# A change to a kernel

A Trainium2 kernel in raw Bass. Each change is traced through the code before it is run; then its result is given, and at the end why.

## The inputs

From the reference program:

~~~python
kernel_name = 'mk_adj_preln_d1_adj_128_a03a24'
_drawn_inputs = setup_inputs
def setup_inputs(seed: int = 0):
    np.random.seed(seed)
    _w = jnp.asarray
    def _rec_inputs():
        import jax
        import jax.numpy as jnp
        _gk = jax.random.key(seed)
        x = -0.000929 + 1 * jax.random.normal(jax.random.fold_in(_gk, 1), (8192, 128), jnp.float32)
        _a = jax.random.bernoulli(jax.random.fold_in(_gk, 2), 0.000976562, (8192, 8192))
        _a = jnp.logical_or(_a, jnp.eye(8192, dtype=bool))
        _af = _a.astype(jnp.float32)
        _af = _af * jax.random.uniform(jax.random.fold_in(_gk, 3), (8192, 8192), jnp.float32, 0.05, 1e+09)
        adj = _af
        return x, adj
    x, adj = _rec_inputs()
    def _L0_gnn_setup():
        import jax, jax.numpy as jnp
        import numpy as np
        N, F_IN, F_OUT, H = (8192, 128, 128, 4)
        NEG = -1000000000.0
        key = jax.random.key(seed)
        k1, k2, k3, k4, k5 = jax.random.split(key, 5)
        x = jax.random.normal(k1, (N, F_IN), dtype=jnp.float32)
        edge = jax.random.uniform(k2, (N, N)) < 0.05
        mask = jnp.where(edge, 0.0, NEG).astype(jnp.float32)
        def xavier(k, shape, fan_in, fan_out):
            lim = float(np.sqrt(6.0 / (fan_in + fan_out)))
            return jax.random.uniform(k, shape, minval=-lim, maxval=lim, dtype=jnp.float32)
        W = xavier(k3, (H, F_IN, F_OUT), F_IN, F_OUT)
        a_src = xavier(k4, (H, F_OUT), F_OUT, 1)
        a_tgt = xavier(k5, (H, F_OUT), F_OUT, 1)
        return {'x': x, 'mask': mask, 'W': W, 'a_src': a_src, 'a_tgt': a_tgt}
    _L0_gnn_all = _L0_gnn_setup()
    _L0_gnn_in = {k: v for k, v in _L0_gnn_all.items() if k in ('W', 'a_src', 'a_tgt', )}
    del _L0_gnn_all
    return {
        "x": x,
        "adj": adj,
        "L0_gnn_W": _L0_gnn_in["W"],
        "L0_gnn_a_src": _L0_gnn_in["a_src"],
        "L0_gnn_a_tgt": _L0_gnn_in["a_tgt"],
    }
def setup_inputs(seed=0):
    import zlib
    import numpy as np
    out = dict(_drawn_inputs(seed))
    spreads = {}
    factors = {}
    for name, (base, spread) in spreads.items():
        noise = np.random.default_rng([zlib.crc32(name.encode()), seed]).standard_normal(out[name].shape)
        drawn = base * np.exp(spread * noise) if base else spread * noise
        out[name] = jnp.asarray(drawn.astype(out[name].dtype))
    for name, factor in factors.items():
        out[name] = (out[name] * factor).astype(out[name].dtype)
    return out
~~~

## The kernel

This version passes the check below. Parts that the changes do not touch are left out, as marked.

~~~python
from contextlib import ExitStack
import concourse.bass as bass
from concourse import mybir
P = 128
F32 = mybir.dt.float32
I32 = mybir.dt.int32
U32 = mybir.dt.uint32
ALU = mybir.AluOpType
ACT = mybir.ActivationFunctionType
AX = mybir.AxisListType
EPS = 1e-5
SLOPE = 0.2
KAPPA = 2.0 ** -5
GAP = 16.5 / KAPPA
UNDERFLOW = 105.0
ROUNDING = 2.0 ** -22
class Arena:
    def __init__(self, tensor, start=0):
        self.tensor, self.at = tensor, start
    def take(self, dims, dt=F32):
        words = 1
        for d in dims:
            words *= d
        assert self.at + words <= self.tensor.shape[1], (self.at, words)
        v = self.tensor[:, self.at:self.at + words]
        self.at += words
        if dt != F32:
            v = v.bitcast(dt)
        names = "abcd"[:len(dims)]
        if len(dims) > 1:
            v = v.rearrange("p (" + " ".join(names) + ") -> p " + " ".join(names),
                            **{n: d for n, d in zip(names, dims)})
        return v
def gat_kernel(nc, x, adj, W, a_src, a_tgt, out):
    N, F = x.shape
    H, _, O = W.shape
    NT = N // P
    CH = 8
    NC = NT // CH
    assert F == P and O == P and H * O == 512 and NT % (2 * CH) == 0
    with ExitStack() as ctx:
        def sb(name, shape, dt=F32):
            return ctx.enter_context(nc.sbuf_tensor(name, shape, dt))
        c = dict(N=N, F=F, H=H, O=O, NT=NT, CH=CH, NC=NC)
        c["w_sb"] = sb("w_sb", [P, H, O])
        c["wst"] = sb("wst", [P, 2 * H])
        c["ident"] = sb("ident", [P, P])
        c["ones"] = sb("ones", [P, P])
# ... lines 49 to 52 left out
        c["arena"] = sb("arena", [P, 52200])
# ... lines 54 to 57 left out
        c["psum"] = [ctx.enter_context(nc.psum_tensor(f"ps{b}", [P, 1024], F32)) for b in range(4)]
        peaked_path(nc, ctx, c, W, a_src, a_tgt)
        dense_path(nc, ctx, c)
def peaked_path(nc, ctx, c, W, a_src, a_tgt):
    N, F, H, O, NT = (c[k] for k in ("N", "F", "H", "O", "NT"))
    w_sb, wst, ident, ones, mean, rstd, nmr, flag = (
        c[k] for k in ("w_sb", "wst", "ident", "ones", "mean", "rstd", "nmr", "flag"))
    x_t, out_t, adj_r = (c[k] for k in ("x_t", "out_t", "adj_r"))
    NP = 4
    PT = NT // NP
    G = 8
    RT = NT // G
    RC = RT * P
    NQ = 3
    WIDE = NQ * P
    FULL = NT // NQ
    STRIPS = FULL + 1
    BODY = 3
    RING = 12
    AHEAD = RING - G
    LEAD = 3
    CHUNKS = NQ * G
    assert FULL * NQ + 1 == NT and FULL % BODY == 0 and BODY * G % RING == 0
    F1 = F + 1
    def sem(name):
        return ctx.enter_context(nc.semaphore(name))
    sums = nc.dram_tensor("sums", [N + P, F], F32).ap()
    sums_t = sums.rearrange("(t p) f -> p t f", p=P)
    sums_rows = sums.rearrange("(p t) f -> p (t f)", p=P)
    ZERO = (N + P) // P * F // 13
    A = Arena(c["arena"])
# ... lines 89 to 95 left out
    first = A.take([1])
# ... lines 97 to 110 left out
    bad = A.take([4])
    tot = A.take([NT])
    wsq = A.take([2 * H])
    flag_f = A.take([1])
    half = A.take([NT])
    var = A.take([NT])
    B = Arena(c["arena"], S0 + (RING - 1) * RT * WIDE)
    a_bc = B.take([2, H, O])
    a_w = B.take([2, H, O])
    stats = B.take([NT, 6])
    assert B.at <= S0 + RING * RT * WIDE
    D = Arena(c["arena"], S0)
    BT = 4
    agg = D.take([NT, F])
    stage = D.take([2, RC])
    x_rows = D.take([2, RT, F])
    v = D.take([2 * RT // BT, BT, H, O])
    e = D.take([2, 2, H, O])
    s2 = D.take([2, BT, 2, O])
    s1 = D.take([2 * RT // BT, BT, O])
    osb = D.take([2, RT, O])
    assert D.at <= S0 + RING * RT * WIDE
    turned_ps = [c["psum"][b][:, :].rearrange("p (t i) -> p t i", i=P) for b in range(2)]
    cells_ps = c["psum"][2]
    idx_ps = c["psum"][3][:, 0:NQ * P].rearrange("p (q i) -> p q i", i=P)
    sum_ps = c["psum"][3][:, 512:512 + NQ * F1].rearrange("p (q f) -> p q f", f=F1)
    proj_ps = [c["psum"][b] for b in range(2)]
    agg_ps = [c["psum"][2 + b] for b in range(2)]
    s_w = sem("weights_landed")
    s_x = [sem(f"x{i}_landed") for i in range(NP)]
    s_ones = sem("ones_set")
    s_ident = sem("ident_set")
    s_zero = sem("zero_set")
    s_const = sem("constants_set")
# ... lines 145 to 151 left out
    f_turn = sem("chunk_turned")
# ... lines 153 to 169 left out
    f_target = sem("target_rows")
# ... lines 171 to 173 left out
    t_agg = [sem(f"sums{k}_landed") for k in range(G)]
    t_turn = sem("tail_sums_turned")
    t_stage = sem("tail_sums_staged")
    t_x = [sem(f"x_rows{b}_landed") for b in range(2)]
    t_p = sem("tail_projected")
    t_v = sem("tail_v")
    t_e = sem("tail_exp")
    t_u = sem("tail_exp_below_one")
    t_m = sem("tail_elu")
    t_s2 = sem("tail_two_heads")
    t_s1 = sem("tail_head_sum")
    t_o = sem("tail_rows")
    t_out = [sem(f"tail_stored{b}") for b in range(2)]
    g_d = sem("check_vector")
    g_n = sem("check_norms")
    g_b = sem("check_turned")
    def number(g, i):
        return g * BODY + i
    def former_of(g, i):
        return (g, i - 1) if i else (g - 1, BODY - 1)
    def latter_of(g, i):
        return (g, i + 1) if i + 1 < BODY else (g + 1, 0)
    def known(g):
        return isinstance(g, int)
    def first_strip(g, i):
        return known(g) and number(g, i) == 0
    def last_strip(g, i):
        return known(g) and number(g, i) == FULL
    def subs(g, i):
        return 1 if last_strip(g, i) else NQ
    def strips_of(engine, body):
        for i in range(BODY):
            body(0, i)
        with engine.Fori(1, FULL // BODY - 1) as g:
            for i in range(BODY):
                body(g, i)
        for i in range(BODY):
            body(FULL // BODY - 1, i)
        body(FULL // BODY, 0)
    def slot(i, r):
        return (i * G + r) % RING
    def landed(g, i, r):
        return g * (16 * BODY * G // RING) + 16 * ((i * G + r) // RING + 1)
    def piece(i, r, nq):
        return ring[:, slot(i, r), 0:RT * nq * P].rearrange("p (t j) -> p t j", t=RT)
    def acc_of(nq):
        return acc[:, 0:RT * nq * P].rearrange("p (t j) -> p t j", t=RT)
    def order(nq):
        if nq == 1:
            return [(r, 0) for r in range(G)]
        return [(r, q) for q in range(nq) for r in range(LEAD)] + [(r, q) for r in range(LEAD, G) for q in range(nq)]
    def at(Q, n):
        return Q * CHUNKS + n
    def turned_before(Q, r):
        old = r - AHEAD if r >= AHEAD else r - AHEAD + G
        last = max(n for n, (rr, _) in enumerate(order(NQ)) if rr == old)
        return at(Q - (1 if r >= AHEAD else 2), last + 1)
    def added_before(engine, g, i):
        if not known(g) or number(g, i) > 1:
            engine.wait_ge(f_added, (number(g, i) - 1) * (NQ * 16))
    def tail_of(engine, body):
        with engine.Fori(0, G // 2 - 1) as kk:
            body(kk, True)
        body(G // 2 - 1, False)
    IDX_AT, SUM_AT, COPY_AT = 11, 16, 18
    NB = 2 * RT // BT
    STORED = 16 * (RT // BT)
    CHECKS = 20
    with nc.Block() as block:
        @block.sync
        def _(sp):
            sp.dma_start(w_sb[:, :, :], W.rearrange("h f o -> f h o")).then_inc(s_w, 16)
            sp.dma_start(a_bc[:, 0], a_src.partition_broadcast(P)).then_inc(s_w, 16)
            sp.dma_start(a_bc[:, 1], a_tgt.partition_broadcast(P)).then_inc(s_w, 16)
            for i in range(NP):
                sp.dma_start(h[:, i * PT:(i + 1) * PT, 0:F], x_t[:, i * PT:(i + 1) * PT, :]).then_inc(s_x[i], 16)
            sp.wait_ge(s_zero, 1)
            sp.dma_start(sums_rows, zero.unsqueeze(1).to_broadcast([P, 13, ZERO])).then_inc(s_cleared, 16)
            def strip(g, i):
                nq, Q = subs(g, i), number(g, i)
                for r in range(G):
                    if not (known(g) and Q * G + r < RING):
                        sp.wait_ge(f_turn, turned_before(Q, r))
                    elif slot(i, r) == RING - 1:
                        sp.wait_ge(s_set, 3)
                        sp.wait_ge(s_stat, 1)
                    cols = bass.ds(Q * WIDE, nq * P)
                    sp.dma_start(piece(i, r, nq), adj_r[r, :, :, cols]).then_inc(f_in[slot(i, r)], 16)
            strips_of(sp, strip)
            sp.wait_ge(f_turn, NT * G)
            for q in range(2):
                sp.dma_start(x_rows[:, q], x_t[:, q * RT:(q + 1) * RT, :]).then_inc(t_x[q], 16)
            sp.wait_ge(f_added, NT * 16)
            for k in range(G):
                sp.dma_start(agg[:, k * RT:(k + 1) * RT, :], sums_t[:, k * RT:(k + 1) * RT, :]).then_inc(t_agg[k], 16)
            def tail(kk, more):
                for q in range(2):
                    for b in range(RT // BT):
                        sp.wait_ge(t_o, (kk * 2 + q) * (RT // BT) + b + 1)
                        sp.dma_start(out_t[:, bass.ds((kk * 2 + q) * RT + b * BT, BT), :],
                                     osb[:, q, b * BT:(b + 1) * BT]).then_inc(t_out[q], 16)
                    if more:
                        sp.dma_start(x_rows[:, q], x_t[:, bass.ds((kk * 2 + q + 2) * RT, RT), :]).then_inc(t_x[q], 16)
            tail_of(sp, tail)
            for q in range(2):
                sp.wait_ge(t_out[q], STORED * (G // 2 + 1))
        @block.gpsimd
        def _(pool):
            pool.memset(zero, 0.0).then_inc(s_zero, 1)
            pool.memset(ones[:, :], 1.0).then_inc(s_ones, 1)
            pool.wait_ge(s_ones, 1)
            pool.affine_select(ident[:, :], ones[:, :], pattern=[[-1, P]], compare_op=ALU.is_equal,
                               fill=0.0, base=0, channel_multiplier=1).then_inc(s_ident, 1)
            pool.iota(place, [[1, RT], [RT, P]], 0, 0, allow_small_or_imprecise_dtypes=True)
            pool.iota(range_at, [[RC, G]], 0, 0, allow_small_or_imprecise_dtypes=True)
            pool.iota(first, [[0, 1]], -P // 2, 1, allow_small_or_imprecise_dtypes=True)
            pool.iota(dummy, [[0, 1]], N, 1, allow_small_or_imprecise_dtypes=True).then_inc(s_const, 1)
            pool.sem_inc(f_kept, BODY)
            pool.sem_inc(t_s1, 2)
            pool.sem_inc(t_out[0], STORED)
            pool.sem_inc(t_out[1], STORED)
            def former(g, i):
                nq, Q = subs(g, i), number(g, i)
                pool.wait_ge(f_exp, at(Q, nq * G) + 2)
                pool.tensor_copy(hist[:, bass.ds(Q * NQ, nq), :], cert[:, i, 0:nq, :]).then_inc(f_kept, 1)
                pool.wait_ge(f_rows, Q + 1)
                pool.wait_ge(f_target, Q + 1)
                for q in range(nq):
                    if not (first_strip(g, i) and q == 0):
                        pool.wait_ge(f_added, (Q * NQ + q) * 16)
                    pool.sem_inc(w_pool, 1)
                    pool.indirect_dma_start(sums, bass.IndirectOffsetOnAxis(target[:, i, q:q + 1], 0), rows[:, i, q, 0:F],
                                            None, compute_op=ALU.add).then_inc(f_added, 16)
            def strip(g, i):
                if not first_strip(g, i):
                    former(*former_of(g, i))
            pool.wait_ge(s_cleared, 16)
            strips_of(pool, strip)
            former(FULL // BODY, 0)
            def tail(kk, more):
                for b in range(NB):
                    n = kk * NB + b
                    pool.wait_ge(t_m, (n + 1) * (BT // 2) + 2)
                    pool.wait_ge(t_s1, n + 1)
                    pool.tensor_tensor(s2[:, b % 2], v[:, b, :, 0:2, :], v[:, b, :, 2:4, :], ALU.add).then_inc(t_s2, 1)
                    pool.wait_ge(t_s2, n + NB + 1)
                    pool.tensor_tensor(s1[:, b], s2[:, b % 2, :, 0, :], s2[:, b % 2, :, 1, :], ALU.add).then_inc(t_s1, 1)
            tail_of(pool, tail)
        @block.tensor
        def _(pe):
            def turn_maxima(g, i, q):
                nq, s = subs(g, i), number(g, i) * NQ + q
                pe.wait_ge(f_max, s + 1)
                if not (first_strip(g, i) and q == 0):
                    pe.wait_ge(f_up, s)
                for u in range(RT):
                    mm = pe.transpose(cells_ps[:, u * P:(u + 1) * P], acc_of(nq)[:, u, q * P:(q + 1) * P], ident[:, :])
                mm.then_inc(f_mt, 1)
            def turn_idx(g, i):
                pe.wait_ge(f_idx, number(g, i) + 1)
                for q in range(subs(g, i)):
                    mm = pe.transpose(idx_ps[:, q, :], idx[:, i, q:q + 1].to_broadcast([P, P]), ident[:, :])
                mm.then_inc(f_idt, 1)
            def sum_same(g, i):
                Q = number(g, i)
                pe.wait_ge(f_same, Q + 1)
                if not first_strip(g, i):
                    pe.wait_ge(f_rows, Q)
                for q in range(subs(g, i)):
                    mm = pe.matmul(sum_ps[:, q, :], same[:, q, :],
                                   h[:, bass.ds(Q * NQ + q, 1), :].rearrange("p t f -> p (t f)"),
                                   start=True, stop=True)
                mm.then_inc(f_sum, 1)
            def strip(g, i):
                nq, Q = subs(g, i), number(g, i)
                chunks = order(nq)
                turn_maxima(g, i, 0)
                for n, (r, q) in enumerate(chunks):
                    if nq > 1 and n % LEAD == 0 and 0 < n // LEAD < nq:
                        turn_maxima(g, i, n // LEAD)
                    pe.wait_ge(f_exp, at(Q, n) + 1)
                    if q == 0:
                        pe.wait_ge(f_in[slot(i, r)], landed(g, i, r))
                    for m in range(RT):
                        mm = pe.transpose(turned_ps[n % 2][:, m, :], piece(i, r, nq)[:, m, q * P:(q + 1) * P], ident[:, :])
                    mm.then_inc(f_turn, 1)
                    if not first_strip(g, i):
                        if n == min(IDX_AT, nq * G - 3):
                            turn_idx(*former_of(g, i))
                        if n == min(SUM_AT, nq * G - 1):
                            sum_same(*former_of(g, i))
            def turn_sums(k):
                pe.wait_ge(t_agg[k], 16)
                for m in range(RT):
                    mm = pe.transpose(agg_ps[k % 2][:, m * P:(m + 1) * P], agg[:, k * RT + m, :], ident[:, :])
                mm.then_inc(t_turn, 1)
            def tail(k):
                pe.wait_ge(t_stage, k + 1)
                for m in range(0, RT, 2):
                    pe.wait_ge(t_v, (k * RT + m) // 2 + 1)
                    for i in range(2):
                        mm = pe.matmul(proj_ps[m // 2 % 2][:, i * H * O:(i + 1) * H * O],
                                       stage[:, k % 2, (m + i) * P:(m + i + 1) * P],
                                       w_sb[:, :, :].rearrange("f h o -> f (h o)"), start=True, stop=True)
                    mm.then_inc(t_p, 1)
                if k + 2 < G:
                    turn_sums(k + 2)
            pe.wait_ge(s_ident, 1)
            pe.wait_ge(f_h, NT)
            strips_of(pe, strip)
            turn_idx(FULL // BODY, 0)
            sum_same(FULL // BODY, 0)
            pe.wait_ge(f_exp, NT * G + 2)
            pe.wait_ge(g_d, 1)
            pe.matmul(proj_ps[1][:, 512:512 + 2 * H], ones[:, :], wsq[:, :], start=True, stop=True).then_inc(g_n, 1)
            pe.wait_ge(g_d, CHECKS - 2)
            pe.transpose(proj_ps[1][0:1, 0:P], bad[:, 0:1], ident[:, :]).then_inc(g_b, 1)
            pe.wait_ge(f_rows, STRIPS)
            pe.wait_ge(f_target, STRIPS)
            turn_sums(0)
            turn_sums(1)
            pe.wait_ge(g_d, CHECKS)
            for k in range(G):
                tail(k)
        @block.scalar
        def _(act):
            def strip(g, i):
                nq, Q = subs(g, i), number(g, i)
                seen = set()
                for n, (r, q) in enumerate(order(nq)):
                    if q not in seen:
                        seen.add(q)
                        act.wait_ge(f_nb, Q * NQ + q + 1)
                    act.wait_ge(f_turn, at(Q, n) + 1)
                    act.activation(turned_ps[n % 2], turned_ps[n % 2], ACT.Exp, scale=KAPPA, bias=cert[:, i, q, G:G + 1],
                                   accum_out=cert[:, i, q, r:r + 1]).then_inc(f_exp, 1)
                    if not first_strip(g, i) and n == min(COPY_AT, nq * G - 1):
                        copy_sum(*former_of(g, i))
            def copy_sum(g, i):
                nq = subs(g, i)
                act.wait_ge(f_sum, number(g, i) + 1)
                added_before(act, g, i)
                act.copy(rows[:, i, 0:nq, :], sum_ps[:, 0:nq, :]).then_inc(f_rows, 1)
            def stage_sums(k, q):
                act.wait_ge(t_turn, k + 1)
                act.copy(stage[:, q, :], agg_ps[q][:, :]).then_inc(t_stage, 1)
            def tail(kk, more):
                for w in range(RT):
                    n = kk * RT + w
                    act.wait_ge(t_v, n + 3)
                    act.wait_ge(t_m, n + 1)
                    act.activation(e[:, w % 2], v[:, 2 * w // BT, 2 * w % BT:2 * w % BT + 2], ACT.Exp).then_inc(t_e, 1)
                    act.wait_ge(t_e, n + 1)
                    act.activation(e[:, w % 2], e[:, w % 2], ACT.Relu, scale=-1.0, bias=1.0).then_inc(t_u, 1)
                    if more and w % (RT // 2) == RT // 2 - 1:
                        stage_sums(kk * 2 + w // (RT // 2) + 2, w // (RT // 2))
            act.sem_inc(f_exp, 2)
            act.wait_ge(s_const, 1)
            act.activation(h[:, :, F], first.to_broadcast([P, NT]), ACT.Exp, scale=-1.0).then_inc(s_weight, 1)
            act.wait_ge(s_stat, 3)
            act.activation(half[:, :], var[:, :], ACT.Sqrt).then_inc(s_sqrt, 1)
            act.wait_ge(s_stat, 5)
            with act.Fori(0, NT) as t:
                tile = h[:, bass.ds(t, 1), 0:F].rearrange("p t f -> p (t f)")
                act.activation(tile, tile, ACT.Relu, scale=rstd[:, bass.ds(t, 1)],
                               bias=nmr[:, bass.ds(t, 1)]).then_inc(f_h, 1)
            strips_of(act, strip)
            copy_sum(FULL // BODY, 0)
            stage_sums(0, 0)
            stage_sums(1, 1)
            tail_of(act, tail)
        @block.vector
        def _(dve):
            def piece_max(g, i, r):
                nq, Q = subs(g, i), number(g, i)
                if r == 1:
                    dve.wait_ge(f_in[slot(i, 0)], landed(g, i, 0))
                    dve.wait_ge(f_in[slot(i, 1)], landed(g, i, 1))
                    dve.tensor_tensor(acc_of(nq), piece(i, 0, nq), piece(i, 1, nq), ALU.max).then_inc(f_acc, 1)
                else:
                    dve.wait_ge(f_in[slot(i, r)], landed(g, i, r))
                    dve.wait_ge(f_acc, Q * (G - 2) + r - 1)
                    dve.tensor_tensor(acc_of(nq), acc_of(nq), piece(i, r, nq), ALU.max).then_inc(f_acc, 1)
            def last_max(g, i, q):
                nq, Q = subs(g, i), number(g, i)
                cols = slice(q * P, (q + 1) * P)
                if q == 0:
                    dve.wait_ge(f_in[slot(i, G - 1)], landed(g, i, G - 1))
                    dve.wait_ge(f_acc, (Q + 1) * (G - 2))
                dve.tensor_tensor(acc_of(nq)[:, :, cols], acc_of(nq)[:, :, cols], piece(i, G - 1, nq)[:, :, cols],
                                  ALU.max).then_inc(f_max, 1)
            def column_max(g, i, q):
                Q = number(g, i)
                s = Q * NQ + q
                dve.wait_ge(f_mt, s + 1)
                dve.tensor_reduce(cmx[:, i, q:q + 1], cells_ps[:, :], AX.X, ALU.max).then_inc(f_mx, 1)
                if q == 0:
                    dve.wait_ge(f_kept, Q + 1)
                dve.wait_ge(f_mx, s + 1)
                dve.tensor_scalar(cert[:, i, q, G:G + 1], cmx[:, i, q:q + 1], -KAPPA, None, ALU.mult).then_inc(f_nb, 1)
                dve.scalar_tensor_tensor(cells_ps[:, :], cells_ps[:, :], cmx[:, i, q:q + 1], place,
                                         ALU.is_equal, ALU.mult, accum_out=in_range[:, i, q:q + 1]).then_inc(f_up, 1)
            def find_rows(g, i):
                nq, Q = subs(g, i), number(g, i)
                dve.wait_ge(f_exp, at(Q, nq * G) + 2)
                dve.scalar_tensor_tensor(junk[:, 0:nq, :], cert[:, i, 0:nq, 0:G], 0.5,
                                         range_at.unsqueeze(1).to_broadcast([P, nq, G]),
                                         ALU.is_ge, ALU.mult).then_inc(f_hit, 1)
                dve.wait_ge(f_hit, Q + 1)
                dve.tensor_reduce(base[:, 0:nq], junk[:, 0:nq, :], AX.X, ALU.add).then_inc(f_base, 1)
                dve.wait_ge(f_base, Q + 1)
                dve.wait_ge(f_up, Q * NQ + nq)
                dve.tensor_tensor(found[:, 0:nq], base[:, 0:nq], in_range[:, i, 0:nq], ALU.add).then_inc(f_found, 1)
                dve.wait_ge(f_found, Q + 1)
                dve.tensor_scalar(idx[:, i, 0:nq], found[:, 0:nq], N - 1.0, None, ALU.min).then_inc(f_idx, 1)
            def find_same(g, i):
                nq, Q = subs(g, i), number(g, i)
                dve.wait_ge(f_idt, Q + 1)
                if not first_strip(g, i):
                    dve.wait_ge(f_sum, Q)
                dve.tensor_tensor(same[:, 0:nq, :], idx_ps[:, 0:nq, :],
                                  idx[:, i, 0:nq].unsqueeze(2).to_broadcast([P, nq, P]), ALU.is_equal).then_inc(f_same, 1)
            def find_target(g, i):
                nq, Q = subs(g, i), number(g, i)
                dve.wait_ge(f_rows, Q + 1)
                dve.tensor_scalar(later[:, 0:nq], rows[:, i, 0:nq, F], first, dummy, ALU.is_ge, ALU.mult).then_inc(f_later, 1)
                added_before(dve, g, i)
                dve.wait_ge(f_later, Q + 1)
                dve.tensor_tensor(target[:, i, 0:nq], later[:, 0:nq], idx[:, i, 0:nq], ALU.max).then_inc(f_target, 1)
            def strip(g, i):
                nq = subs(g, i)
                after, before = latter_of(g, i), former_of(g, i)
                last_max(g, i, 0)
                for q in range(nq):
                    if q + 1 < nq:
                        last_max(g, i, q + 1)
                    column_max(g, i, q)
                if not last_strip(g, i):
                    piece_max(*after, 1)
                if not first_strip(g, i):
                    find_rows(*before)
                if not last_strip(g, i):
                    piece_max(*after, 2)
                if not first_strip(g, i):
                    find_same(*before)
                if not last_strip(g, i):
                    piece_max(*after, 3)
                    piece_max(*after, 4)
                if not first_strip(g, i):
                    find_target(*before)
                if not last_strip(g, i):
                    piece_max(*after, 5)
                    piece_max(*after, 6)
            def tail(kk, more, first=False):
                def elu(w):
                    dve.wait_ge(t_u, kk * RT + w + 1)
                    at = 2 * (w % RT)
                    tiles = v[:, at // BT, at % BT:at % BT + 2].rearrange("p t h o -> p (t h o)")
                    dve.scalar_tensor_tensor(tiles, e[:, w % 2].rearrange("p t h o -> p (t h o)"), -1.0, tiles,
                                             ALU.mult, ALU.max).then_inc(t_m, 1)
                def finish(m):
                    back = 1 if m < 0 else 0
                    b = m // BT + back * NB
                    q, at = b * BT // RT, b * BT % RT
                    dve.wait_ge(t_s1, (kk - back) * NB + b + 3)
                    dve.wait_ge(t_x[q], (kk - back + 1) * 16)
                    dve.wait_ge(t_out[q], (kk - back + 1) * STORED)
                    dve.scalar_tensor_tensor(osb[:, q, at:at + BT, :], s1[:, b], 1.0 / H,
                                             x_rows[:, q, at:at + BT, :], ALU.mult, ALU.add).then_inc(t_o, 1)
                for w in range(RT):
                    n = kk * RT + w
                    m = 2 * w
                    if m % BT == 0 and not (first and m < 3 * BT):
                        finish(m - 3 * BT)
                    dve.wait_ge(t_p, n + 1)
                    if m % BT == 0:
                        dve.wait_ge(t_s2, kk * NB + m // BT + 1)
                    dve.tensor_tensor(v[:, m // BT, m % BT:m % BT + 2],
                                      h[:, bass.ds(2 * n, 2), 0:F].unsqueeze(2).to_broadcast([P, 2, H, O]),
                                      proj_ps[w % 2].rearrange("p (t h o) -> p t h o", t=2, h=H), ALU.add).then_inc(t_v, 1)
                    if w > 1 or not first:
                        elu(w - 2)
                if not more:
                    elu(RT - 2)
                    elu(RT - 1)
                    for b in range(NB - 3, NB):
                        finish(b * BT)
            dve.sem_inc(t_v, 2)
            dve.sem_inc(t_m, 2)
            dve.sem_inc(t_s2, NB)
            for i in range(NP):
                dve.wait_ge(s_x[i], 16)
                for t in range(i * PT, (i + 1) * PT):
# ... lines 567 to 571 left out
            dve.tensor_tensor(half, me, mo, ALU.subtract)
            dve.tensor_tensor(var, qe, qo, ALU.add).then_inc(s_stat, 1)
            dve.wait_ge(s_stat, 1)
            dve.tensor_scalar(mean[:, :], mean[:, :], 0.5, None, ALU.mult)
            dve.tensor_scalar(var, var, 1.0 / F, EPS, ALU.mult, ALU.add)
            dve.scalar_tensor_tensor(half, half, 0.25, half, ALU.mult, ALU.mult).then_inc(s_stat, 1)
            dve.wait_ge(s_stat, 2)
            dve.tensor_tensor(var, var, half, ALU.add).then_inc(s_stat, 1)
            dve.wait_ge(s_const, 1)
            dve.wait_ge(s_weight, 1)
            dve.tensor_scalar(first, h[:, 0, F:F1], 2.5, None, ALU.mult).then_inc(s_first, 1)
            dve.wait_ge(s_w, 48)
            for k in range(2):
                ins = dve.tensor_tensor(a_w[:, k], w_sb[:, :, :], a_bc[:, k], ALU.mult)
            ins.then_inc(s_set, 1)
            dve.wait_ge(s_set, 2)
            dve.tensor_reduce(wst[:, :].rearrange("p (k h) -> p k h", k=2), a_w, AX.X, ALU.add).then_inc(s_set, 1)
            dve.wait_ge(s_set, 3)
            dve.tensor_tensor(wsq, wst[:, :], wst[:, :], ALU.mult).then_inc(g_d, 1)
            dve.wait_ge(s_sqrt, 1)
            dve.reciprocal(rstd[:, :], half).then_inc(s_stat, 1)
            dve.wait_ge(s_stat, 4)
            dve.scalar_tensor_tensor(nmr[:, :], mean[:, :], -1.0, rstd[:, :], ALU.mult, ALU.mult).then_inc(s_stat, 1)
            dve.wait_ge(s_first, 1)
            for r in range(1, G - 1):
# ... lines 597 to 600 left out
            find_target(FULL // BODY, 0)
            dve.wait_ge(f_kept, STRIPS + BODY)
            lim, neg, nrm = small[:, 0:1], small[:, 1:2], small[:, 2:3]
            count = [1]
            def done(ins):
                ins.then_inc(g_d, 1)
                count[0] += 1
                dve.wait_ge(g_d, count[0])
# ... lines 609 to 618 left out
            done(dve.tensor_scalar(lim, lim, 0.0, None, ALU.max))
            done(dve.tensor_tensor(lim, lim, lim, ALU.mult))
            dve.wait_ge(g_n, 1)
            done(dve.tensor_reduce(nrm, proj_ps[1][:, 512:512 + 2 * H], AX.X, ALU.max))
            done(dve.tensor_scalar(nrm, nrm, 4.0 * F * 1.02, None, ALU.mult))
            done(dve.tensor_tensor(nrm, nrm, lim, ALU.is_lt))
            done(dve.tensor_scalar(bad[:, 2:3], nrm, -1.0, 1.0, ALU.mult, ALU.add))
            done(dve.tensor_tensor(bad[:, 0:1], bad[:, 1:2], bad[:, 2:3], ALU.max))
            dve.wait_ge(g_b, 1)
            done(dve.tensor_reduce(flag_f[0:1, 0:1], proj_ps[1][0:1, 0:P], AX.X, ALU.max))
            done(dve.tensor_copy(flag[:, :], flag_f[0:1, 0:1]))
            assert count[0] == CHECKS
            tail(0, True, first=True)
            with dve.Fori(1, G // 2 - 1) as kk:
                tail(kk, True)
            tail(G // 2 - 1, False)
def dense_path(nc, ctx, c):
    N, H, O, NT, CH, NC = (c[k] for k in ("N", "H", "O", "NT", "CH", "NC"))
    w_sb, wst, ident, rstd, nmr, flag, x_t, out_t, adj_t = (
        c[k] for k in ("w_sb", "wst", "ident", "rstd", "nmr", "flag", "x_t", "out_t", "adj_t"))
    def sem(name):
        return ctx.enter_context(nc.semaphore(name))
    A = Arena(c["arena"])
# ... lines 642 to 691 left out
    COMB = 4
    FINAL = 4
    def dense(eng, program):
        go = eng.value_load(flag[0:1, 0:1], min_val=0, max_val=1)
        with eng.If(go > 0):
            program(eng)
    def dense_sync(sp):
        sp.dma_start(h, x_t).then_inc(d_h0, 16)
        sp.sem_inc(d_out, 16)
        with sp.Fori(0, NT) as j:
            with sp.Fori(0, NC // 2) as c:
                for b in range(2):
                    n = j * NC + c * 2 + b
                    sp.wait_ge(d_turn, n + 1)
                    sp.dma_start(nat[b].rearrange("p (c j) -> p c j", c=CH),
                                 adj_t[:, bass.ds((c * 2 + b) * CH, CH), bass.ds(j * P, P)]).then_inc(d_nat[b], 16)
        with sp.Fori(0, NT) as t:
            sp.wait_ge(d_fin, t + 1)
            sp.dma_start(xrow, x_t[:, t, :]).then_inc(d_x, 16)
            with sp.Fori(0, NC // 2) as g:
                for b in range(2):
# ... lines 713 to 719 left out
        def turn_h(k):
            pe.wait_ge(d_hc, k + 1)
            pe.transpose(pH, hc, ident[:, :]).then_inc(d_hps, 1)
            pe.wait_ge(d_hT, k + 1)
        def spread_src():
            for hd in range(H):
                mm = pe.matmul(pW[:, hd, :], w_bc[:, hd, :], hT, start=True, stop=True, skip_group_check=True)
            return mm
        def turn_adj(n, b, cycle):
            pe.wait_ge(d_nat[b], (cycle + 1) * 16)
            pe.wait_ge(d_z, n + 1)
            for c in range(CH):
                mm = pe.transpose(pT[b][:, c, :], nat[b][:, c * P:(c + 1) * P], ident[:, :])
            mm.then_inc(d_turn, 1)
# ... lines 734 to 764 left out
        def copy_h(k, t):
            act.copy(hc, h[:, t, :]).then_inc(d_hc, 1)
            act.wait_ge(d_hps, k + 1)
            act.copy(hT, pH).then_inc(d_hT, 1)
            act.wait_ge(d_small, k + 1)
# ... lines 770 to 797 left out
        def scores(n, src, tgt, T):
            dve.wait_ge(d_zfree, n + 1)
            dve.tensor_tensor(z[:, :, :, :], src, tgt, ALU.add).then_inc(d_u, 1)
            dve.wait_ge(d_u, n + 1)
            dve.scalar_tensor_tensor(z[:, :, :, :], z[:, :, :, :], SLOPE, z[:, :, :, :],
                                     ALU.mult, ALU.max).then_inc(d_l, 1)
            dve.wait_ge(d_l, n + 1)
            dve.wait_ge(d_turn, n + 3)
            dve.tensor_tensor(z[:, :, :, :], z[:, :, :, :],
                              T[:, :, :].rearrange("p (g c) i -> p g c i", g=1).to_broadcast([P, H, CH, P]),
                              ALU.add).then_inc(d_z, 1)
            dve.wait_ge(d_z, n + 3)
# ... lines 810 to 882 left out
        def _(sp):
            dense(sp, dense_sync)
        @block.tensor
        def _(pe):
            dense(pe, dense_tensor)
        @block.scalar
        def _(act):
            dense(act, dense_scalar)
        @block.vector
        def _(dve):
            dense(dve, dense_vector)
_INS = ["x", "adj", "L0_gnn_W", "L0_gnn_a_src", "L0_gnn_a_tgt"]
def kernel(**inputs):
# ... lines 896 to 900 left out
    for name in _INS:
        a = np.ascontiguousarray(inputs[name])
        arrays[f"in_{name}"] = a
        args.append(nc.dram_tensor(f"in_{name}", a.shape, mybir.dt.from_np(a.dtype), kind="ExternalInput").ap())
    shape = inputs["x"].shape
    args.append(nc.dram_tensor("out", shape, F32, kind="ExternalOutput").ap())
# ... lines 907 to 910 left out
~~~

## The check

Each version is built for the chip and then run in the instruction-level simulator with its race detector on. The run must end, and the outputs must be finite and agree with the reference within bounds. A version can fail by a data race, a semaphore race, a deadlock, NaN or inf, wrong values, a read of memory that it has not written, or a refusal by the build. The simulator fills memory that was never written with NaN and refuses most reads of bytes that still belong to an earlier tile.

## Change 1, to the kernel above

~~~diff
--- before.py
+++ after.py
@@ -1,3 +1,4 @@
+import math
 from contextlib import ExitStack
 import concourse.bass as bass
 from concourse import mybir
@@ -14,6 +15,8 @@
 GAP = 16.5 / KAPPA
 UNDERFLOW = 105.0
 ROUNDING = 2.0 ** -22
+PART = 0.25
+E_BIAS = -1.0 - 2.0 * math.log(2.0)
 class Arena:
     def __init__(self, tensor, start=0):
         self.tensor, self.at = tensor, start
@@ -79,6 +82,8 @@
     CHUNKS = NQ * G
     assert FULL * NQ + 1 == NT and FULL % BODY == 0 and BODY * G % RING == 0
     F1 = F + 1
+    QUAD = 4
+    PAIRS = NT // 2
     def sem(name):
         return ctx.enter_context(nc.semaphore(name))
     sums = nc.dram_tensor("sums", [N + P, F], F32).ap()
@@ -114,28 +119,31 @@
     flag_f = A.take([1])
     half = A.take([NT])
     var = A.take([NT])
+    e_bias = A.take([1])
     B = Arena(c["arena"], S0 + (RING - 1) * RT * WIDE)
     a_bc = B.take([2, H, O])
     a_w = B.take([2, H, O])
     stats = B.take([NT, 6])
     assert B.at <= S0 + RING * RT * WIDE
     D = Arena(c["arena"], S0)
-    BT = 4
     agg = D.take([NT, F])
-    stage = D.take([2, RC])
-    x_rows = D.take([2, RT, F])
-    v = D.take([2 * RT // BT, BT, H, O])
+    x_rows = D.take([NT, O])
+    osb = D.take([NT, O])
+    w_part = D.take([H, O])
+    eye_part = D.take([P])
+    stage = D.take([2, QUAD * P])
     e = D.take([2, 2, H, O])
-    s2 = D.take([2, BT, 2, O])
-    s1 = D.take([2 * RT // BT, BT, O])
-    osb = D.take([2, RT, O])
+    m = D.take([4, 2, H, O])
+    s2 = D.take([4, 2, 2, O])
+    s1 = D.take([4, 2, O])
     assert D.at <= S0 + RING * RT * WIDE
     turned_ps = [c["psum"][b][:, :].rearrange("p (t i) -> p t i", i=P) for b in range(2)]
     cells_ps = c["psum"][2]
     idx_ps = c["psum"][3][:, 0:NQ * P].rearrange("p (q i) -> p q i", i=P)
     sum_ps = c["psum"][3][:, 512:512 + NQ * F1].rearrange("p (q f) -> p q f", f=F1)
-    proj_ps = [c["psum"][b] for b in range(2)]
-    agg_ps = [c["psum"][2 + b] for b in range(2)]
+    v_ps = [c["psum"][b][:, :].rearrange("p (t h o) -> p t h o", t=2, h=H) for b in range(3)]
+    agg_ps = [c["psum"][3][:, b * QUAD * P:(b + 1) * QUAD * P] for b in range(2)]
+    check_ps = c["psum"][1][:, 512:1024]
     s_w = sem("weights_landed")
     s_x = [sem(f"x{i}_landed") for i in range(NP)]
     s_ones = sem("ones_set")
@@ -174,16 +182,16 @@
     t_agg = [sem(f"sums{k}_landed") for k in range(G)]
     t_turn = sem("tail_sums_turned")
     t_stage = sem("tail_sums_staged")
-    t_x = [sem(f"x_rows{b}_landed") for b in range(2)]
-    t_p = sem("tail_projected")
+    t_x = sem("tail_x_landed")
+    t_part = sem("tail_quarters_ready")
+    t_one = sem("tail_h_plus_one")
     t_v = sem("tail_v")
     t_e = sem("tail_exp")
-    t_u = sem("tail_exp_below_one")
     t_m = sem("tail_elu")
     t_s2 = sem("tail_two_heads")
     t_s1 = sem("tail_head_sum")
     t_o = sem("tail_rows")
-    t_out = [sem(f"tail_stored{b}") for b in range(2)]
+    t_out = sem("tail_stored")
     g_d = sem("check_vector")
     g_n = sem("check_norms")
     g_b = sem("check_turned")
@@ -231,13 +239,7 @@
     def added_before(engine, g, i):
         if not known(g) or number(g, i) > 1:
             engine.wait_ge(f_added, (number(g, i) - 1) * (NQ * 16))
-    def tail_of(engine, body):
-        with engine.Fori(0, G // 2 - 1) as kk:
-            body(kk, True)
-        body(G // 2 - 1, False)
     IDX_AT, SUM_AT, COPY_AT = 11, 16, 18
-    NB = 2 * RT // BT
-    STORED = 16 * (RT // BT)
     CHECKS = 20
     with nc.Block() as block:
         @block.sync
@@ -261,22 +263,17 @@
                     sp.dma_start(piece(i, r, nq), adj_r[r, :, :, cols]).then_inc(f_in[slot(i, r)], 16)
             strips_of(sp, strip)
             sp.wait_ge(f_turn, NT * G)
-            for q in range(2):
-                sp.dma_start(x_rows[:, q], x_t[:, q * RT:(q + 1) * RT, :]).then_inc(t_x[q], 16)
+            for k in range(2):
+                tiles = slice(k * NT // 2, (k + 1) * NT // 2)
+                sp.dma_start(x_rows[:, tiles, :], x_t[:, tiles, :]).then_inc(t_x, 16)
             sp.wait_ge(f_added, NT * 16)
             for k in range(G):
                 sp.dma_start(agg[:, k * RT:(k + 1) * RT, :], sums_t[:, k * RT:(k + 1) * RT, :]).then_inc(t_agg[k], 16)
-            def tail(kk, more):
-                for q in range(2):
-                    for b in range(RT // BT):
-                        sp.wait_ge(t_o, (kk * 2 + q) * (RT // BT) + b + 1)
-                        sp.dma_start(out_t[:, bass.ds((kk * 2 + q) * RT + b * BT, BT), :],
-                                     osb[:, q, b * BT:(b + 1) * BT]).then_inc(t_out[q], 16)
-                    if more:
-                        sp.dma_start(x_rows[:, q], x_t[:, bass.ds((kk * 2 + q + 2) * RT, RT), :]).then_inc(t_x[q], 16)
-            tail_of(sp, tail)
-            for q in range(2):
-                sp.wait_ge(t_out[q], STORED * (G // 2 + 1))
+            for k in range(NT // QUAD):
+                tiles = slice(k * QUAD, (k + 1) * QUAD)
+                sp.wait_ge(t_o, (k + 1) * QUAD // 2)
+                sp.dma_start(out_t[:, tiles, :], osb[:, tiles, :]).then_inc(t_out, 16)
+            sp.wait_ge(t_out, 16 * NT // QUAD)
         @block.gpsimd
         def _(pool):
             pool.memset(zero, 0.0).then_inc(s_zero, 1)
@@ -289,9 +286,7 @@
             pool.iota(first, [[0, 1]], -P // 2, 1, allow_small_or_imprecise_dtypes=True)
             pool.iota(dummy, [[0, 1]], N, 1, allow_small_or_imprecise_dtypes=True).then_inc(s_const, 1)
             pool.sem_inc(f_kept, BODY)
-            pool.sem_inc(t_s1, 2)
-            pool.sem_inc(t_out[0], STORED)
-            pool.sem_inc(t_out[1], STORED)
+            pool.memset(e_bias, E_BIAS).then_inc(s_const, 1)
             def former(g, i):
                 nq, Q = subs(g, i), number(g, i)
                 pool.wait_ge(f_exp, at(Q, nq * G) + 2)
@@ -310,15 +305,11 @@
             pool.wait_ge(s_cleared, 16)
             strips_of(pool, strip)
             former(FULL // BODY, 0)
-            def tail(kk, more):
-                for b in range(NB):
-                    n = kk * NB + b
-                    pool.wait_ge(t_m, (n + 1) * (BT // 2) + 2)
-                    pool.wait_ge(t_s1, n + 1)
-                    pool.tensor_tensor(s2[:, b % 2], v[:, b, :, 0:2, :], v[:, b, :, 2:4, :], ALU.add).then_inc(t_s2, 1)
-                    pool.wait_ge(t_s2, n + NB + 1)
-                    pool.tensor_tensor(s1[:, b], s2[:, b % 2, :, 0, :], s2[:, b % 2, :, 1, :], ALU.add).then_inc(t_s1, 1)
-            tail_of(pool, tail)
+            for w in range(PAIRS):
+                pool.wait_ge(t_m, w + 1)
+                if w >= 4:
+                    pool.wait_ge(t_s1, w - 3)
+                pool.tensor_tensor(s2[:, w % 4], m[:, w % 4, :, 0:2, :], m[:, w % 4, :, 2:4, :], ALU.add).then_inc(t_s2, 1)
         @block.tensor
         def _(pe):
             def turn_maxima(g, i, q):
@@ -363,21 +354,24 @@
                         if n == min(SUM_AT, nq * G - 1):
                             sum_same(*former_of(g, i))
             def turn_sums(k):
-                pe.wait_ge(t_agg[k], 16)
-                for m in range(RT):
-                    mm = pe.transpose(agg_ps[k % 2][:, m * P:(m + 1) * P], agg[:, k * RT + m, :], ident[:, :])
+                if k * QUAD % RT == 0:
+                    pe.wait_ge(t_agg[k * QUAD // RT], 16)
+                if k >= 2:
+                    pe.wait_ge(t_stage, k - 1)
+                for u in range(QUAD):
+                    mm = pe.transpose(agg_ps[k % 2][:, u * P:(u + 1) * P], agg[:, k * QUAD + u, :], ident[:, :])
                 mm.then_inc(t_turn, 1)
-            def tail(k):
+            def project(w):
+                k = w * 2 // QUAD
                 pe.wait_ge(t_stage, k + 1)
-                for m in range(0, RT, 2):
-                    pe.wait_ge(t_v, (k * RT + m) // 2 + 1)
-                    for i in range(2):
-                        mm = pe.matmul(proj_ps[m // 2 % 2][:, i * H * O:(i + 1) * H * O],
-                                       stage[:, k % 2, (m + i) * P:(m + i + 1) * P],
-                                       w_sb[:, :, :].rearrange("f h o -> f (h o)"), start=True, stop=True)
-                    mm.then_inc(t_p, 1)
-                if k + 2 < G:
-                    turn_sums(k + 2)
+                if w >= 3:
+                    pe.wait_ge(t_m, w - 2)
+                for i in range(2):
+                    at = (w * 2 + i) % QUAD * P
+                    pe.matmul(v_ps[w % 3][:, i], stage[:, k % 2, at:at + P], w_part, start=True, stop=False)
+                    mm = pe.matmul(v_ps[w % 3][:, i], eye_part,
+                                   h[:, w * 2 + i, 0:F].unsqueeze(1).to_broadcast([P, H, O]), start=False, stop=True)
+                mm.then_inc(t_v, 1)
             pe.wait_ge(s_ident, 1)
             pe.wait_ge(f_h, NT)
             strips_of(pe, strip)
@@ -385,16 +379,20 @@
             sum_same(FULL // BODY, 0)
             pe.wait_ge(f_exp, NT * G + 2)
             pe.wait_ge(g_d, 1)
-            pe.matmul(proj_ps[1][:, 512:512 + 2 * H], ones[:, :], wsq[:, :], start=True, stop=True).then_inc(g_n, 1)
+            pe.matmul(check_ps[:, 0:2 * H], ones[:, :], wsq[:, :], start=True, stop=True).then_inc(g_n, 1)
             pe.wait_ge(g_d, CHECKS - 2)
-            pe.transpose(proj_ps[1][0:1, 0:P], bad[:, 0:1], ident[:, :]).then_inc(g_b, 1)
+            pe.transpose(check_ps[0:1, 0:P], bad[:, 0:1], ident[:, :]).then_inc(g_b, 1)
             pe.wait_ge(f_rows, STRIPS)
-            pe.wait_ge(f_target, STRIPS)
             turn_sums(0)
             turn_sums(1)
             pe.wait_ge(g_d, CHECKS)
-            for k in range(G):
-                tail(k)
+            pe.wait_ge(t_part, 2)
+            for k in range(NT // QUAD):
+                pe.wait_ge(t_one, k * QUAD // RT + 1)
+                for w in range(k * QUAD // 2, (k + 1) * QUAD // 2):
+                    project(w)
+                if k + 2 < NT // QUAD:
+                    turn_sums(k + 2)
         @block.scalar
         def _(act):
             def strip(g, i):
@@ -414,19 +412,11 @@
                 act.wait_ge(f_sum, number(g, i) + 1)
                 added_before(act, g, i)
                 act.copy(rows[:, i, 0:nq, :], sum_ps[:, 0:nq, :]).then_inc(f_rows, 1)
-            def stage_sums(k, q):
+            def stage_sums(k):
                 act.wait_ge(t_turn, k + 1)
-                act.copy(stage[:, q, :], agg_ps[q][:, :]).then_inc(t_stage, 1)
-            def tail(kk, more):
-                for w in range(RT):
-                    n = kk * RT + w
-                    act.wait_ge(t_v, n + 3)
-                    act.wait_ge(t_m, n + 1)
-                    act.activation(e[:, w % 2], v[:, 2 * w // BT, 2 * w % BT:2 * w % BT + 2], ACT.Exp).then_inc(t_e, 1)
-                    act.wait_ge(t_e, n + 1)
-                    act.activation(e[:, w % 2], e[:, w % 2], ACT.Relu, scale=-1.0, bias=1.0).then_inc(t_u, 1)
-                    if more and w % (RT // 2) == RT // 2 - 1:
-                        stage_sums(kk * 2 + w // (RT // 2) + 2, w // (RT // 2))
+                if k >= 2:
+                    act.wait_ge(t_v, (k - 1) * QUAD // 2)
+                act.copy(stage[:, k % 2, :], agg_ps[k % 2]).then_inc(t_stage, 1)
             act.sem_inc(f_exp, 2)
             act.wait_ge(s_const, 1)
             act.activation(h[:, :, F], first.to_broadcast([P, NT]), ACT.Exp, scale=-1.0).then_inc(s_weight, 1)
@@ -439,9 +429,23 @@
                                bias=nmr[:, bass.ds(t, 1)]).then_inc(f_h, 1)
             strips_of(act, strip)
             copy_sum(FULL // BODY, 0)
-            stage_sums(0, 0)
-            stage_sums(1, 1)
-            tail_of(act, tail)
+            act.wait_ge(f_turn, NT * G)
+            act.activation(w_part, w_sb[:, :, :], ACT.Copy, scale=PART).then_inc(t_part, 1)
+            act.activation(eye_part, ident[:, :], ACT.Copy, scale=PART).then_inc(t_part, 1)
+            for k in range(G):
+                tiles = h[:, k * RT:(k + 1) * RT, 0:F]
+                act.activation(tiles, tiles, ACT.Relu, bias=1.0).then_inc(t_one, 1)
+            act.wait_ge(s_const, 2)
+            stage_sums(0)
+            stage_sums(1)
+            for w in range(PAIRS):
+                act.wait_ge(t_v, w + 1)
+                if w >= 2:
+                    act.wait_ge(t_m, w - 1)
+                act.activation(e[:, w % 2], v_ps[w % 3], ACT.Exp, scale=1.0 / PART, bias=e_bias).then_inc(t_e, 1)
+                k = w * 2 // QUAD + 2
+                if w % 2 == 1 and k < NT // QUAD:
+                    stage_sums(k)
         @block.vector
         def _(dve):
             def piece_max(g, i, r):
@@ -524,43 +528,22 @@
                 if not last_strip(g, i):
                     piece_max(*after, 5)
                     piece_max(*after, 6)
-            def tail(kk, more, first=False):
-                def elu(w):
-                    dve.wait_ge(t_u, kk * RT + w + 1)
-                    at = 2 * (w % RT)
-                    tiles = v[:, at // BT, at % BT:at % BT + 2].rearrange("p t h o -> p (t h o)")
-                    dve.scalar_tensor_tensor(tiles, e[:, w % 2].rearrange("p t h o -> p (t h o)"), -1.0, tiles,
-                                             ALU.mult, ALU.max).then_inc(t_m, 1)
-                def finish(m):
-                    back = 1 if m < 0 else 0
-                    b = m // BT + back * NB
-                    q, at = b * BT // RT, b * BT % RT
-                    dve.wait_ge(t_s1, (kk - back) * NB + b + 3)
-                    dve.wait_ge(t_x[q], (kk - back + 1) * 16)
-                    dve.wait_ge(t_out[q], (kk - back + 1) * STORED)
-                    dve.scalar_tensor_tensor(osb[:, q, at:at + BT, :], s1[:, b], 1.0 / H,
-                                             x_rows[:, q, at:at + BT, :], ALU.mult, ALU.add).then_inc(t_o, 1)
-                for w in range(RT):
-                    n = kk * RT + w
-                    m = 2 * w
-                    if m % BT == 0 and not (first and m < 3 * BT):
-                        finish(m - 3 * BT)
-                    dve.wait_ge(t_p, n + 1)
-                    if m % BT == 0:
-                        dve.wait_ge(t_s2, kk * NB + m // BT + 1)
-                    dve.tensor_tensor(v[:, m // BT, m % BT:m % BT + 2],
-                                      h[:, bass.ds(2 * n, 2), 0:F].unsqueeze(2).to_broadcast([P, 2, H, O]),
-                                      proj_ps[w % 2].rearrange("p (t h o) -> p t h o", t=2, h=H), ALU.add).then_inc(t_v, 1)
-                    if w > 1 or not first:
-                        elu(w - 2)
-                if not more:
-                    elu(RT - 2)
-                    elu(RT - 1)
-                    for b in range(NB - 3, NB):
-                        finish(b * BT)
-            dve.sem_inc(t_v, 2)
-            dve.sem_inc(t_m, 2)
-            dve.sem_inc(t_s2, NB)
+            def elu(w):
+                dve.wait_ge(t_e, w + 1)
+                if w >= 4:
+                    dve.wait_ge(t_s2, w - 3)
+                dve.scalar_tensor_tensor(m[:, w % 4], e[:, w % 2], PART, v_ps[w % 3],
+                                         ALU.min, ALU.max).then_inc(t_m, 1)
+            def sum_heads(w):
+                dve.wait_ge(t_s2, w + 1)
+                if w >= 4:
+                    dve.wait_ge(t_o, w - 3)
+                dve.tensor_tensor(s1[:, w % 4], s2[:, w % 4, :, 0, :], s2[:, w % 4, :, 1, :], ALU.add).then_inc(t_s1, 1)
+            def finish(w):
+                tiles = slice(2 * w, 2 * w + 2)
+                dve.wait_ge(t_s1, w + 1)
+                dve.scalar_tensor_tensor(osb[:, tiles, :], s1[:, w % 4], -1.0, x_rows[:, tiles, :],
+                                         ALU.add, ALU.add).then_inc(t_o, 1)
             for i in range(NP):
                 dve.wait_ge(s_x[i], 16)
                 for t in range(i * PT, (i + 1) * PT):
@@ -619,19 +602,23 @@
             done(dve.tensor_scalar(lim, lim, 0.0, None, ALU.max))
             done(dve.tensor_tensor(lim, lim, lim, ALU.mult))
             dve.wait_ge(g_n, 1)
-            done(dve.tensor_reduce(nrm, proj_ps[1][:, 512:512 + 2 * H], AX.X, ALU.max))
+            done(dve.tensor_reduce(nrm, check_ps[:, 0:2 * H], AX.X, ALU.max))
             done(dve.tensor_scalar(nrm, nrm, 4.0 * F * 1.02, None, ALU.mult))
             done(dve.tensor_tensor(nrm, nrm, lim, ALU.is_lt))
             done(dve.tensor_scalar(bad[:, 2:3], nrm, -1.0, 1.0, ALU.mult, ALU.add))
             done(dve.tensor_tensor(bad[:, 0:1], bad[:, 1:2], bad[:, 2:3], ALU.max))
             dve.wait_ge(g_b, 1)
-            done(dve.tensor_reduce(flag_f[0:1, 0:1], proj_ps[1][0:1, 0:P], AX.X, ALU.max))
+            done(dve.tensor_reduce(flag_f[0:1, 0:1], check_ps[0:1, 0:P], AX.X, ALU.max))
             done(dve.tensor_copy(flag[:, :], flag_f[0:1, 0:1]))
             assert count[0] == CHECKS
-            tail(0, True, first=True)
-            with dve.Fori(1, G // 2 - 1) as kk:
-                tail(kk, True)
-            tail(G // 2 - 1, False)
+            dve.wait_ge(t_x, 32)
+            for w in range(PAIRS + 3):
+                if w < PAIRS:
+                    elu(w)
+                if 2 <= w < PAIRS + 2:
+                    sum_heads(w - 2)
+                if w >= 3:
+                    finish(w - 3)
 def dense_path(nc, ctx, c):
     N, H, O, NT, CH, NC = (c[k] for k in ("N", "H", "O", "NT", "CH", "NC"))
     w_sb, wst, ident, rstd, nmr, flag, x_t, out_t, adj_t = (
~~~

### Trace

1. Hunks in order.
 - Constants: `PART = 0.25`, `E_BIAS = -1.0 - 2.0 * math.log(2.0)`, `QUAD = 4`, `PAIRS = NT // 2` = 32.
 - Arena: A gains `e_bias` (one word). D is laid out anew: `agg`, `x_rows`, `osb` whole, then `w_part`, `eye_part`, `stage`, `e`, `m`, `s2`, `s1`.
 - PSUM: `v_ps` takes tensors 0 to 2, `agg_ps` the two halves of tensor 3, `check_ps` half of tensor 1.
 - Semaphores: `t_x` and `t_out` become single, `t_part` and `t_one` are new, `t_p` and `t_u` go.
 - sync: x loaded in two halves, 16 stores. gpsimd: memset of `e_bias`, three presets removed, only the two-head sum kept.
 - tensor: `turn_sums` by four tiles, `project` with two accumulating matmuls, wait on `f_target` removed.
 - scalar: scaled copies of W and identity, h raised by one, one Exp per pair.
 - vector: `elu`, `sum_heads`, `finish`; its presets removed.

2. Space in D, in words: agg, x_rows, osb 3 × 8192 = 24576; w_part 512; eye_part 128; stage 1024; e 2048; m 4096; s2 2048; s1 1024. Total 35456, against 12 × 8 × 384 = 36864. The assert holds. A grows by 4 bytes; its total lies partly in lines left out, so it cannot be formed.

3. Does the algebra still give ELU? PSUM holds 0.25·(agg·W) + 0.25·(h+1) = 0.25(s+1). Exp computes exp(4·0.25(s+1) − 1 − 2 ln 2) = 0.25·exp(s). `ALU.min` with 0.25, then `ALU.max` with 0.25(s+1): for s > 0 it is 0.25(s+1), for s < 0 it is 0.25·exp(s). Four heads sum to mean + 1, and `finish` adds −1 and x. A large finite exp is cut by the min. The values agree with the old formula.

4. `act.activation(tiles, tiles, ACT.Relu, bias=1.0)` changes h in place. Who still reads the old h? The last `sum_same` on PE does; ACT has passed `copy_sum(FULL // BODY, 0)`, which waits `f_sum` ≥ 22 = STRIPS. Column F is not in the slice. h is nonnegative from the earlier Relu, so Relu(h+1) = h+1. The dense path reloads through `sp.dma_start(h, x_t)`, and `ident` and `w_sb` are only read.

5. Who owned the ring bytes that `w_part`, `eye_part` and `e` take? ACT waits `f_turn` ≥ 512 first, so every PE read is done. The vector reads of the last strip precede `f_nb`, which ACT itself waited on before the strip's Exp. The landing DMAs were waited on by PE through `f_in`. SP's `x_rows` loads follow the same `f_turn` wait, and chunks late in the last strip need an Exp that needed `f_nb`. DVE first writes `m` after `t_e`, and Pool writes `s2` after `t_m`. The region is free.

6. Does dropping `pe.wait_ge(f_target, STRIPS)` expose anything? `turn_sums(0)` overwrites bank 6, formerly `idx_ps`: its reader `find_same` raised `f_same`, awaited in `sum_same`. `turn_sums(1)` overwrites bank 7, formerly `sum_ps`: its reader raised `f_rows`, still awaited. `find_target` reads only SBUF. Moreover `t_agg` follows SP's `f_added` ≥ 1024, and those scatters needed `f_target`.

7. First use of `v_ps`. Tensors 0 and 1 were `turned_ps`; PE waits `f_exp` ≥ 514, all Exps done. Tensor 2 was `cells_ps`; the last `f_up` was awaited by `find_rows` before `f_idx`, which PE awaited in `turn_idx`. `check_ps` is bank 3; both DVE reads end before `g_d` reaches CHECKS, awaited before any `project`. Removing the old proj/agg split leaves no reader behind.

8. Matmul legality: each `v_ps[w % 3][:, i]` is 512 fp32, one bank. The first has `start=True, stop=False`, the second `start=False, stop=True`, adjacent, one group per bank. The Trainium skill's PSUM page has the first matmul clear the bits of its bank and the next add; i=0 and i=1 use different banks. The h operand repeats by step 0 to H × O = 512, matching w_part's shape.

9. Ring of three PSUM tensors. project(0..2) run free. project(3) waits `t_m` ≥ 1, so elu(0) has read it, and elu(0) waited `t_e` ≥ 1, so Exp(0) has too. project(31) waits 29, elu(28) done, 31 % 3 = 28 % 3. ACT on w+1 and DVE on w use different tensors, so no shared bank.

10. Stage slots. stage_sums(2) waits `t_turn` ≥ 3 and `t_v` ≥ 2: pairs 0 and 1 have used slot 0. stage_sums(15) waits 28: pairs 26 and 27, group 13. turn_sums(k) waits `t_stage` ≥ k−1, so group k−2 has been copied. Agg landings: odd k skips `t_agg`, but k = 1 covers tiles 4 to 7, within `t_agg[0]`.

11. Can these wait in a circle? ACT after Exp(1) calls stage_sums(2), which needs turn_sums(2); PE issues that after project(1), needing only `t_agg[1]` and `t_stage` ≥ 1. project(4) then needs `t_stage` ≥ 3. w=27 calls k=15, and later k is refused by `k < NT // QUAD`, matching PE's `k + 2`. `t_one` for k=15 asks 60 // 8 + 1 = 8, exactly the increments. `t_part` is 2. ACT reaches them without needing the check phase, so no cycle there.

12. e, m, s2, s1. Exp(w) waits `t_m` ≥ w−1, elu(w−2) done. elu(4) waits `t_s2` ≥ 1; Pool w=4 waits `t_s1` ≥ 1; sum_heads(4) waits `t_o` ≥ 1. DVE at w=6 runs elu(6), sum_heads(4), finish(3); finish(0) ran at w=3. elu(8) needs Pool 4, which needs sum_heads(0), run at w=2. Tail w=34 runs finish(31). Progress holds.

13. Stores: `t_o` ≥ 2(k+1) covers tiles 4k to 4k+3; the final wait is 16 × 16 = 256 on 16 stores. `t_x` is awaited at 32, the full sum of both loads, before any finish, which avoids the DMA page's warning on partial counts in a shared semaphore.

14. `s_const` now gets a second increment. Waits at 1 are met by the iota; the memset follows on the same Pool queue, and ACT waits 2 before using `e_bias`. Same-queue completion could be questioned across Q7 cores, but each instruction signals after all cores finish and each core works in order.

15. Operands: elu has one PSUM input; Pool touches only SBUF; `e_bias` is [P, 1]. The 4-D views passed to scalar_tensor_tensor are contiguous, as are those of z in the dense code. In `elu`, `m` is the outer tile; PE's `for m` stays inside its own function. A rebinding in the vector lines left out cannot be judged.

16. No fault was found. The riskiest new access is the in-place rise of h, closed by `act.wait_ge(f_sum, number(g, i) + 1)` in the last `copy_sum`; next is the reuse of `v_ps`, closed by `pe.wait_ge(t_m, w - 2)`. The forecast is a pass, with the unformed arena total as a small remaining doubt.

Verdict before the run: it passes the check (chance of passing: 84 in 100).

### Result

The version passed the check.

## Why change 1 passed

A near version failed with a data race:

~~~text
RaceCondition: Single-core race (core 0)
WRITE(arena) without proper synchronization with prior op READ(arena) which is DVE instruction #646, but this WRITE is only synchronized with DVE instructions through #643.
Prior Instruction I-5533 : DVE TensorScalarPtr wait:S[tail_head_sum]>=1 out=[dt.float32@arena_set+24640:[[52200, 128], [1, 256]]] in=[dt.float32@arena_set+42688:[[52200, 128], [1, 256]], -1, dt.float32@arena_set+16448:[[52200, 128], [1, 256]]] op0=AluOpType.add reverse0=False op1=AluOpType.add reverse1=False apply_transpose=False is_tensor_scalar_addr=False is_scalar_tensor_tensor=True is_tensor_tensor_scan=False negate_second_output=False  update:S[tail_rows]++1
[cut]
~~~

From that version to this one:

~~~diff
--- before.py
+++ after.py
@@ -136,5 +136,5 @@
     m = D.take([4, 2, H, O])
     s2 = D.take([4, 2, 2, O])
-    s1 = D.take([2, 2, O])
+    s1 = D.take([4, 2, O])
     assert D.at <= S0 + RING * RT * WIDE
     turned_ps = [c["psum"][b][:, :].rearrange("p (t i) -> p t i", i=P) for b in range(2)]
@@ -537,9 +537,11 @@
             def sum_heads(w):
                 dve.wait_ge(t_s2, w + 1)
-                dve.tensor_tensor(s1[:, w % 2], s2[:, w % 4, :, 0, :], s2[:, w % 4, :, 1, :], ALU.add).then_inc(t_s1, 1)
+                if w >= 4:
+                    dve.wait_ge(t_o, w - 3)
+                dve.tensor_tensor(s1[:, w % 4], s2[:, w % 4, :, 0, :], s2[:, w % 4, :, 1, :], ALU.add).then_inc(t_s1, 1)
             def finish(w):
                 tiles = slice(2 * w, 2 * w + 2)
                 dve.wait_ge(t_s1, w + 1)
-                dve.scalar_tensor_tensor(osb[:, tiles, :], s1[:, w % 2], -1.0, x_rows[:, tiles, :],
+                dve.scalar_tensor_tensor(osb[:, tiles, :], s1[:, w % 4], -1.0, x_rows[:, tiles, :],
                                          ALU.add, ALU.add).then_inc(t_o, 1)
             for i in range(NP):
~~~

The place most easily broken is the reuse of `s1`, which the vector engine both writes (`sum_heads`) and reads (`finish`). In the near version `s1 = D.take([2, 2, O])` had two slots and `sum_heads` waited only on `t_s2`.

On the vector queue the order is `elu(3)`, `sum_heads(1)`, `finish(0)`, `elu(4)`, `sum_heads(2)`. The message names I-5533: wait `tail_head_sum` ≥ 1, output at 24640 (`osb` tile 0), input at 42688 (`s1` slot 0), so `finish(0)`. The writer is cut from the message; the next write to slot 0 in the code is `sum_heads(2)`, since 2 % 2 = 0. By that count `finish(0)` is #646 and `sum_heads(0)` #643, the last instruction known finished, through the wait on `t_s1`.

The passing version has four slots and `dve.wait_ge(t_o, w - 3)`: `sum_heads(4)` waits for `t_o` ≥ 1, which `finish(0)` raised, and `sum_heads(31)` waits for 28, so `finish(27)` is done.

The deciding rule comes from the message: issue order on the vector engine does not order a write after an earlier read there; a wait or an explicit drain must. The Vector page of the Trainium skill measures this only for a read after a write. Harm on a chip from the near version was not run.

The trace in hindsight. Step 12 decided it. "sum_heads(4) waits `t_o` ≥ 1", with `finish(0)` at w=3, is the refill of the slot that `finish(0)` reads; the near version, whose refill with two slots is `sum_heads(2)`, left it without a wait. The step, though, uses the count mainly to show progress and step 16 ranks other accesses as riskier. 

The printed counts hold: 35456 of 36864 words, `t_v` ≥ 28 for stage 15, 256 on the stores. The pass settles for the simulator the arena total left unformed in step 2, and the possible rebinding left open in step 15. Both rested on left-out lines, as did step 4's remark on the dense path and step 15's on `z`.

To carry over. When a change adds a small ring that one Vector engine both fills and drains, check that each refill comes behind a wait that covers the reader of that slot, such as one on the semaphore that the reader raised, or behind an explicit drain, because the checker does not take queue order as ordering a write after a read.
